# A change to a kernel

A Trainium2 kernel in Tile for eight cores. Each change is traced through the code before it is run; then its result is given, and at the end why.

## The inputs

From the reference program:

~~~python
kernel_name = 'mk_decoder_postln_d1_seqx_r8_4e7def'
~~~

The reference program's inputs, by name, type and shape, before any split over the cores:

~~~text
x: bfloat16 [128, 64, 128]
ctx_1024: bfloat16 [128, 64, 128]
L0_attn_Wq: bfloat16 [128, 128]
L0_attn_bq: bfloat16 [128]
L0_attn_Wk: bfloat16 [128, 128]
L0_attn_bk: bfloat16 [128]
L0_attn_Wv: bfloat16 [128, 128]
L0_attn_bv: bfloat16 [128]
L0_attn_Wg: bfloat16 [128, 128]
L0_attn_bg: bfloat16 [128]
L0_attn_Wo: bfloat16 [128, 128]
L0_attn_bo: bfloat16 [128]
L0_attn_gamma: bfloat16 [128]
L0_attn_beta: bfloat16 [128]
L0_xattn_wq_w: bfloat16 [128, 128]
L0_xattn_wq_b: bfloat16 [128]
L0_xattn_wk_w: bfloat16 [128, 128]
L0_xattn_wk_b: bfloat16 [128]
L0_xattn_wv_w: bfloat16 [128, 128]
L0_xattn_wv_b: bfloat16 [128]
L0_xattn_wo_w: bfloat16 [128, 128]
L0_xattn_wo_b: bfloat16 [128]
L0_ffn_w_qkv: bfloat16 [128, 384]
L0_ffn_w_o: bfloat16 [128, 128]
L0_ffn_g1: bfloat16 [128]
L0_ffn_b1: bfloat16 [128]
L0_ffn_wg: bfloat16 [128, 8]
L0_ffn_w1: bfloat16 [8, 128, 512]
L0_ffn_bb1: bfloat16 [8, 512]
L0_ffn_w2: bfloat16 [8, 512, 128]
L0_ffn_bb2: bfloat16 [8, 128]
L0_ffn_g2: bfloat16 [128]
L0_ffn_b2: bfloat16 [128]
~~~

## The kernel

This version passes the check below.

~~~python
import contextlib
import math
import ml_dtypes
import numpy as np
from concourse import mybir
BF = mybir.dt.bfloat16
F32 = mybir.dt.float32
ACTF = mybir.ActivationFunctionType
ALU = mybir.AluOpType
AX = mybir.AxisListType
NT = 1024
RS8 = 1.0 / math.sqrt(8.0)
ET_ = mybir.EngineType
MANUAL = None
NS = 4
FLAGT = 0.9999
GSETS = [(0, 1, 2), (3,)]
L1ACT = (0, 1)
W = NT // NS
NB = 16 // NS
NTI = 8 // NS
NG = 4 // NS
OFFS = [0, 4, 8, 12]
LNEXP = "natural_log_exp_and_others"
GELU = "gelu_apprx_tanh_and_others"
def input_shard_spec():
    ax = ("core_a", "core_b", "hbm")
    return {"x": (ax, None, None), "ctx_1024": (ax, None, None)}
def tables():
    p = np.arange(128)
    q = np.arange(64)
    ident = np.eye(128)
    cen = np.eye(128) - 1.0 / 128
    ones = np.full((128, 128), 1.0 / 128)
    cmask = (q[None, :] >= (p % 64)[:, None]).astype(np.float64)
    cb = np.concatenate([ident, cen, ones, cmask], axis=1).astype(ml_dtypes.bfloat16)
    pm = ((p[:, None] % 32) // 16 == np.arange(2)[None, :]).astype(np.float64)
    par = ((p[:, None] % 16) // 8 == np.arange(2)[None, :]).astype(np.float64)
    d = q[None, :] - (p % 64)[:, None]
    ret = np.where(d >= 0, np.power(0.99, np.maximum(d, 0)) * RS8, 0.0)
    eps = np.full((128, 1), 1e-5)
    cf = np.concatenate([pm, par, ret, eps, np.eye(128), np.where(d >= 0, 0.0, -1e30)], axis=1).astype(np.float32)
    return cb, cf
def kernel(tc, ins, outs):
    nc = tc.nc
    cb_np, cf_np = tables()
    cb_d = nc.inline_tensor(cb_np, name="cb_tab")
    cf_d = nc.inline_tensor(cf_np, name="cf_tab")
    V, S, T, G, SP = nc.vector, nc.scalar, nc.tensor, nc.gpsimd, nc.sync
    with (
        tc.sbuf_pool(name="const", bufs=1) as cp,
        tc.sbuf_pool(name="act", bufs=1) as ap_,
        tc.sbuf_pool(name="work", bufs=2) as wp,
    ):
        def after(inst, earlier):
            for e in earlier:
                tc.add_manual_dep(inst, e.name, mybir.DependencyInfo(mybir.DependencyClass.NoSync, mybir.DependencyReason.DATA), reason="order")
        acts = []
        def table(name):
            i = S.preload_act_table_set(name)
            after(getattr(i, "ins", i), acts)
            acts.clear()
            return getattr(i, "ins", i)
        def actq(**kw):
            i = S.activation(**kw)
            acts.append(getattr(i, "ins", i))
            return acts[-1]
        S.preload_act_table_set("sigmoid_and_others")
        xin = ap_.tile([128, 8, 128], BF, name="xin")
        cin = ap_.tile([128, 8, 128], BF, name="cin")
        cb = cp.tile([128, cb_np.shape[1]], BF, name="cb")
        cf = cp.tile([128, cf_np.shape[1]], F32, name="cf")
        xv = ins["x"].rearrange("b s d -> (b s) d").rearrange("(t p) d -> p t d", p=128)
        cv = ins["ctx_1024"].rearrange("b s d -> (b s) d").rearrange("(t p) d -> p t d", p=128)
        def wload(eng, key, shape=None, src=None, name=None):
            a = ins[key]
            t = cp.tile(shape or list(a.shape), BF, name=name or key)
            eng.dma_start(out=t[:], in_=src if src is not None else a[:, :])
            return t
        vec1 = ["L0_attn_bg", "L0_attn_bk", "L0_attn_bq"]
        vec2 = ["L0_attn_gamma", "L0_attn_beta", "L0_attn_bo", "L0_xattn_wq_b", "L0_xattn_wk_b", "L0_xattn_wv_b", "L0_xattn_wo_b", "L0_ffn_g1", "L0_ffn_b1"]
        rows1 = cp.tile([32, 128], BF, name="rows1")
        rows2 = cp.tile([32, 128], BF, name="rows2")
        SP.dma_start(out=xin[:, 0:4, :], in_=xv[:, 0:4, :])
        S.dma_start(out=cb[:], in_=cb_d[:, :])
        SP.dma_start(out=xin[:, 4:8, :], in_=xv[:, 4:8, :])
        wk = wload(S, "L0_attn_Wk")
        wq = wload(SP, "L0_attn_Wq")
        S.dma_start(out=cf[:], in_=cf_d[:, :])
        wv = wload(SP, "L0_attn_Wv")
        wg = wload(S, "L0_attn_Wg")
        for i, v in enumerate(vec1):
            G.dma_start(out=rows1[i:i + 1, :], in_=ins[v].rearrange("(o d) -> o d", o=1))
        bvb = cp.tile([128, 128], BF, name="bvb")
        S.dma_start(out=bvb[:], in_=ins["L0_attn_bv"][:].partition_broadcast(128))
        x_wk = wload(SP, "L0_xattn_wk_w")
        x_wv = wload(SP, "L0_xattn_wv_w")
        SP.dma_start(out=cin[:], in_=cv)
        wo = wload(SP, "L0_attn_Wo")
        x_wq = wload(SP, "L0_xattn_wq_w")
        x_wo = wload(SP, "L0_xattn_wo_w")
        for i, v in enumerate(vec2):
            G.dma_start(out=rows2[i:i + 1, :], in_=ins[v].rearrange("(o d) -> o d", o=1))
        f_qkv = wload(SP, "L0_ffn_w_qkv")
        f_wo = wload(SP, "L0_ffn_w_o")
        f_wg = wload(SP, "L0_ffn_wg")
        f_bb2 = wload(SP, "L0_ffn_bb2")
        f_bb1 = wload(SP, "L0_ffn_bb1")
        w1 = wload(SP, "L0_ffn_w1", [128, 8, 512], ins["L0_ffn_w1"].rearrange("e d f -> d e f"))
        w2 = wload(SP, "L0_ffn_w2", [128, 8, 4, 128], ins["L0_ffn_w2"].rearrange("e (p c) d -> p e c d", c=4))
        g2b = cp.tile([128, 128], BF, name="g2b")
        b2b = cp.tile([128, 128], BF, name="b2b")
        for t, k in ((g2b, "L0_ffn_g2"), (b2b, "L0_ffn_b2")):
            SP.dma_start(out=t[:], in_=ins[k][:].partition_broadcast(128))
        ID = cb[:, 0:128]
        CEN = cb[:, 128:256]
        ONE = cb[:, 256:384]
        MSK = cb[:, 384:448]
        PAR = [cf[:, 2 + j:3 + j] for j in range(2)]
        RET = cf[:, 4:68]
        EPS = cf[:, 68:69]
        IDF = cf[:, 69:197]
        neg = cf[:, 197:261]
        vx1 = ap_.tile([128, 16, 8, 32], BF, name="vx1")
        vx2 = ap_.tile([128, 16, 8, 18], BF, name="vx2")
        vx3 = ap_.tile([128, 16, 8, 18], BF, name="vx3")
        V.memset(vx1[:], 0.0)
        for v in (vx2, vx3):
            V.memset(v[:], 0.0)
            for h2 in range(2):
                G.memset(v[64 * h2:64 * h2 + 64, :, :, 9 * h2 + 8:9 * h2 + 9], 1.0)
        mhalf = cp.tile([128, 8], F32, name="mhalf")
        V.memset(mhalf[:], -0.5)
        psum = tc.psum_pool(name="psA", bufs=3)
        pp = psum.__enter__()
        def mi(n=512, dt=F32):
            return pp.tile([128, n], dt, name="mi", tag="mi", bufs=3)
        zcall = pp.tile([128, NT], F32, name="zcall", tag="zcall", bufs=1)
        def zct(st):
            return zcall[:, st * W:(st + 1) * W]
        def sc():
            return pp.tile([128, 512], F32, name="sc", tag="sc", bufs=3)
        def big(name):
            return ap_.tile([128, NT], BF, name=name)
        xT, cT, qT, oT, x1T, x2T, gT, nT, hT = [
            big(n) for n in ("xT", "cT", "qT", "oT", "x1T", "x2T", "gT", "nT", "hT")]
        qm = ap_.tile([128, 2, NT], BF, name="qm")
        kp, k2p = [ap_.tile([128, 16, 2, 64], BF, name=n) for n in ("kp", "k2p")]
        pT = ap_.tile([128, 4, 4, 4, 2, 64], BF, name="pT")
        osb = ap_.tile([128, 8, 128], BF, name="osb")
        rall = ap_.tile([128, 8, 32], F32, name="rall")
        cols1 = cp.tile([128, 32], F32, name="cols1")
        cols2 = cp.tile([128, 32], F32, name="cols2")
        colsb = cp.tile([128, 2, 32], BF, name="colsb")
        mb = cp.tile([128, 2], F32, name="mb")
        bb1c = cp.tile([128, 4, 8], F32, name="bb1c")
        pmw = cp.tile([128, 2, W], BF, name="pmw")
        V.tensor_copy(out=pmw[:], in_=cf[:, 0:2].unsqueeze(2).to_broadcast([128, 2, W]))
        cbias = cp.tile([128, 2], F32, name="cbias")
        woc = cp.tile([128, 128], BF, name="woc")
        fwoc = cp.tile([128, 128], BF, name="fwoc")
        xw = {n: cp.tile([128, 128], BF, name="xw" + n) for n in "qkvo"}
        def col(v):
            if v in vec1:
                i = vec1.index(v)
                return cols1[:, i:i + 1]
            i = vec2.index(v)
            return cols2[:, i:i + 1]
        def colb(v):
            if v in vec1:
                i = vec1.index(v)
                return colsb[:, 0, i:i + 1]
            i = vec2.index(v)
            return colsb[:, 1, i:i + 1]
        def hs(st):
            return slice(st * W, st * W + W)
        def h5(hf):
            return slice(hf * 512, hf * 512 + 512)
        def transpose_in(src, dst, st, ev):
            pt = mi(1024, BF)
            for t in range(NTI):
                T.transpose(pt[:, t * 128:(t + 1) * 128], src[:, st * NTI + t, :], ID)
            ev(dst[:, hs(st)], pt[:, 0:W])
        def vcopy(o, i):
            V.tensor_copy(out=o, in_=i)
        def scopy(o, i):
            S.activation(out=o, in_=i, func=ACTF.Copy)
        def proj(lhsT, rhsT, st):
            pt = mi()
            T.matmul(pt[:, 0:W], lhsT=lhsT, rhs=rhsT[:, hs(st)], start=True, stop=True)
            return pt[:, 0:W]
        def vadd(dst, pt, st, bias):
            if bias is None:
                V.tensor_copy(out=dst[:, hs(st)], in_=pt)
            else:
                V.tensor_scalar(out=dst[:, hs(st)], in0=pt, scalar1=bias, scalar2=None, op0=ALU.add)
        marks = {}
        def kpar(dst, pt, st, bias, dve=False):
            o = dst[:, st * NB:st * NB + NB, :, :]
            pv = pt.rearrange("p (b k) -> p b k", b=NB)
            if bias is None:
                S.activation(out=o[:, :, 0, :], in_=pv, func=ACTF.Copy, scale=PAR[0])
                V.tensor_scalar(out=o[:, :, 1, :], in0=pv, scalar1=PAR[1], scalar2=None, op0=ALU.mult)
            elif dve:
                for h2 in range(2):
                    V.tensor_scalar(out=o[:, :, h2, :], in0=pv, scalar1=bias[0], scalar2=PAR[h2], op0=ALU.add, op1=ALU.mult)
            else:
                S.activation(out=o[:, :, 0, :], in_=pv, func=ACTF.Identity, scale=PAR[0], bias=bias[1])
                V.tensor_scalar(out=o[:, :, 1, :], in0=pv, scalar1=bias[0], scalar2=PAR[1], op0=ALU.add, op1=ALU.mult)
        def qmask(st):
            i = V.tensor_tensor(out=qm[:, :, hs(st)], in0=qT[:, hs(st)].unsqueeze(1).to_broadcast([128, 2, W]), in1=pmw[:], op=ALU.mult)
            marks.setdefault(f"qm{st}", getattr(i, "ins", i))
        def vproj(srcT, wvt, st, g4, bias=None):
            pt = mi()
            pv = pt[:, 0:256].rearrange("p (b a e) -> p b a e", b=4, e=8)
            wr = wvt.rearrange("p (a h e) -> p a h e", h=2, e=8)
            for h2 in range(2):
                o = pv[64 * h2:64 * h2 + 64]
                if bias is not None:
                    br = bias.rearrange("p (a h e) -> p a h e", h=2, e=8)
                    T.matmul(o, lhsT=ONE[:, 0:64], rhs=br[:, :, h2, :].unsqueeze(1).to_broadcast([128, 4, 8, 8]),
                             start=True, stop=False, tile_position=(0, 64 * h2))
                for bi in range(4):
                    b = g4 * 4 + bi
                    T.matmul(o[:, bi], lhsT=srcT[:, b * 64:b * 64 + 64], rhs=wr[:, :, h2, :],
                             start=bias is None, stop=bias is None or bi == 3, tile_position=(0, 64 * h2))
            return pv
        def vevac(pv, vx, g4, w, engs):
            for h2 in range(2):
                r = slice(64 * h2, 64 * h2 + 64)
                engs[h2](vx[r, g4 * 4:g4 * 4 + 4, :, h2 * w:h2 * w + 8], pv[r])
        def groups(st):
            return range(st * NG, st * NG + NG)
        def scores(kp_, g4, gs):
            pts = [sc() for _ in gs]
            for bi in range(4):
                b = g4 * 4 + bi
                for pt, g in zip(pts, gs):
                    r = slice(32 * g, 32 * g + 32)
                    T.matmul(pt[:, bi * 128:(bi + 1) * 128], lhsT=kp_[r, b, :, :], rhs=qm[r, :, b * 64:b * 64 + 64],
                             start=True, stop=True, tile_position=(32 * g, 0))
            return [(g, pt[:].rearrange("p (x q) -> p x q", q=64)) for pt, g in zip(pts, gs)]
        def pdst(g4, g):
            return pT[:, g4, g].rearrange("p b j q -> p (b j) q")
        def plhs(b, pr_):
            return pT[:, b // 4, pr_ // 2, b % 4, pr_ % 2, :]
        def ln_tail(zc, bias, dst, st):
            sq = wp.tile([128, W], BF, name=f"sq{st}")
            if bias is None:
                S.activation(out=sq[:], in_=zc, func=ACTF.Square)
            else:
                S.activation(out=sq[:], in_=zc, func=ACTF.Square, bias=bias)
            yield
            pv = mi()
            T.matmul(pv[:, 0:W], lhsT=ONE, rhs=sq[:], start=True, stop=True)
            lnv = wp.tile([128, W], F32, name=f"lnv{st}")
            S.activation(out=lnv[:], in_=pv[:, 0:W], func=ACTF.Ln, bias=EPS)
            yield
            rs = wp.tile([128, W], F32, name=f"rs{st}")
            actq(out=rs[:], in_=lnv[:], func=ACTF.Exp, scale=-0.5)
            yield
            if bias is None:
                V.tensor_tensor(out=dst[:, hs(st)], in0=zc, in1=rs[:], op=ALU.mult)
            else:
                V.scalar_tensor_tensor(out=dst[:, hs(st)], in0=zc, scalar=bias, in1=rs[:], op0=ALU.add, op1=ALU.mult)
            yield
        def prep1():
            pr = mi(1024, BF)
            T.transpose(pr[:, 0:len(vec1)], rows1[0:len(vec1), :], ID[0:len(vec1), 0:len(vec1)])
            V.tensor_copy(out=cols1[:, 0:len(vec1)], in_=pr[:, 0:len(vec1)])
            V.tensor_copy(out=colsb[:, 0, 0:len(vec1)], in_=pr[:, 0:len(vec1)])
            V.tensor_scalar(out=mb[:, 0:1], in0=col("L0_attn_bk"), scalar1=PAR[0], scalar2=None, op0=ALU.mult)
        def prep_k():
            for nm, src in (("k", x_wk), ("v", x_wv)):
                pt = mi()
                T.matmul(pt[:, 0:128], lhsT=src[:], rhs=ID, start=True, stop=True)
                S.activation(out=xw[nm][:], in_=pt[:, 0:128], func=ACTF.Copy)
            pr = mi(1024, BF)
            T.transpose(pr[:, 0:len(vec2)], rows2[0:len(vec2), :], ID[0:len(vec2), 0:len(vec2)])
            V.tensor_copy(out=cols2[:, 0:len(vec2)], in_=pr[:, 0:len(vec2)])
            V.tensor_copy(out=colsb[:, 1, 0:len(vec2)], in_=pr[:, 0:len(vec2)])
            V.tensor_scalar(out=mb[:, 1:2], in0=col("L0_xattn_wk_b"), scalar1=PAR[0], scalar2=None, op0=ALU.mult)
        def center(src, dst, behind):
            sm = cp.tile([128, 1], F32, name="sm", tag="sm", bufs=2)
            i = V.tensor_reduce(out=sm[:], in_=src[:], axis=AX.X, op=ALU.add)
            after(getattr(i, "ins", i), [marks[behind]])
            V.tensor_scalar(out=sm[:], in0=sm[:], scalar1=1.0 / 128, scalar2=None, op0=ALU.mult)
            V.tensor_scalar(out=dst[:], in0=src[:], scalar1=sm[:], scalar2=None, op0=ALU.subtract)
        def prep_o():
            center(wo, woc, "qm0")
            pt = mi()
            T.matmul(pt[:, 0:1], lhsT=CEN, rhs=colb("L0_attn_bo"), start=True, stop=True)
            V.tensor_copy(out=cbias[:, 0:1], in_=pt[:, 0:1])
        def prep_q():
            pt = mi()
            T.matmul(pt[:, 0:128], lhsT=x_wq[:], rhs=ID, start=True, stop=True)
            S.activation(out=xw["q"][:], in_=pt[:, 0:128], func=ACTF.Copy)
            pt = mi()
            T.matmul(pt[:, 0:128], lhsT=x_wo[:], rhs=CEN, start=True, stop=True)
            S.activation(out=xw["o"][:], in_=pt[:, 0:128], func=ACTF.Copy)
            pt = mi()
            T.matmul(pt[:, 0:1], lhsT=CEN, rhs=colb("L0_xattn_wo_b"), start=True, stop=False)
            T.matmul(pt[:, 0:1], lhsT=xw["o"][:], rhs=colb("L0_xattn_wv_b"), start=False, stop=True)
            V.tensor_copy(out=cbias[:, 1:2], in_=pt[:, 0:1])
        def prep_f():
            center(f_wo, fwoc, "qm1")
            pr = mi(1024, BF)
            for c in range(4):
                T.transpose(pr[:, c * 8:c * 8 + 8], f_bb1[0:8, c::4], ID[0:8, 0:8])
            V.tensor_copy(out=bb1c[:], in_=pr[:, 0:32].rearrange("p (c e) -> p c e", c=4))
        def stage_gate(st):
            pt = proj(wg[:], xT, st)
            actq(out=gT[:, hs(st)], in_=pt, func=ACTF.Sigmoid, bias=col("L0_attn_bg"))
        def ctx_kv(st):
            transpose_in(cin, cT, st, vcopy)
            kpar(k2p, proj(xw["k"][:], cT, st), st, (col("L0_xattn_wk_b"), mb[:, 1:2]))
            yield
            for g4 in groups(st):
                vevac(vproj(cT, xw["v"][:], st, g4), vx2, g4, 9, (scopy, vcopy))
                yield
        def softmax_pv(vx, st, rbase):
            for tp in range(NTI // 2):
                po = mi()
                pov = po[:, 0:288].rearrange("p (t a w) -> p t a w", t=2, a=8)
                for ti in range(2):
                    t = st * NTI + tp * 2 + ti
                    for bb in range(2):
                        b = 2 * t + bb
                        for pr_ in range(8):
                            T.matmul(pov[64 * bb:64 * bb + 64, ti, pr_, :], lhsT=plhs(b, pr_),
                                     rhs=vx[:, b, pr_, :], start=True, stop=True, tile_position=(0, 64 * bb))
                pw = po[:, 0:288].rearrange("p (x w) -> p x w", w=9)
                t0 = st * NTI + tp * 2
                r = rall[:, rbase + t0 // 2, :]
                V.reciprocal(out=r, in_=pw[:, :, 8])
                V.tensor_tensor(out=osb[:, t0:t0 + 2, :].rearrange("p t (h e) -> p (t h) e", e=8),
                                in0=pw[:, :, 0:8], in1=r.unsqueeze(2).to_broadcast([128, 32, 8]), op=ALU.mult)
                yield
            pt = mi(1024, BF)
            for ti in range(NTI):
                T.transpose(pt[:, ti * 128:(ti + 1) * 128], osb[:, st * NTI + ti, :], ID)
            V.tensor_copy(out=oT[:, hs(st)], in_=pt[:, 0:W])
            yield
        def attn_softmax(kp_, vx, st, rbase, causal):
            for g4 in groups(st):
                for gs in GSETS:
                    for g, pt in scores(kp_, g4, gs):
                        o = pdst(g4, g)
                        S.activation(out=o, in_=pt, func=ACTF.Exp, scale=RS8)
                        if causal:
                            (G if g == 0 else V).tensor_tensor(out=o, in0=o, in1=MSK.unsqueeze(1).to_broadcast([128, 8, 64]), op=ALU.mult)
                        yield
            yield from softmax_pv(vx, st, rbase)
        def attn_safe(kp_, vx, st, rbase, causal):
            for g4 in groups(st):
                for g in range(4):
                    ((_, pt),) = scores(kp_, g4, [g])
                    raw = wp.tile([128, 8, 64], F32, name="raw", bufs=1)
                    if causal:
                        V.tensor_tensor(out=raw[:], in0=pt, in1=neg.unsqueeze(1).to_broadcast([128, 8, 64]), op=ALU.add)
                    else:
                        V.tensor_copy(out=raw[:], in_=pt)
                    for bi in range(4):
                        ptt = mi()
                        T.transpose(ptt[:, 0:128], raw[:, 2 * bi:2 * bi + 2, :].rearrange("p x q -> p (x q)"), IDF)
                        mx = wp.tile([128, 2], F32, name="mx", bufs=1)
                        V.tensor_reduce(out=mx[:], in_=ptt[:, 0:128].rearrange("p (h k) -> p h k", h=2), axis=AX.X, op=ALU.max)
                        V.tensor_scalar(out=mx[:], in0=mx[:], scalar1=-RS8, scalar2=None, op0=ALU.mult)
                        pq = wp.tile([128, 128], BF, name="pq", bufs=1)
                        for h2 in range(2):
                            S.activation(out=pq[:, h2 * 64:h2 * 64 + 64], in_=ptt[:, h2 * 64:h2 * 64 + 64], func=ACTF.Exp,
                                         scale=RS8, bias=mx[:, h2:h2 + 1])
                        pb = mi(1024, BF)
                        T.transpose(pb[:, 0:128], pq[:], ID)
                        V.tensor_copy(out=pdst(g4, g)[:, 2 * bi:2 * bi + 2, :], in_=pb[:, 0:128].rearrange("p (x q) -> p x q", x=2))
                    yield
            yield from softmax_pv(vx, st, rbase)
        def stream(st):
            kpar(kp, proj(wk[:], xT, st), st, (col("L0_attn_bk"), mb[:, 0:1]), dve=st == 0)
            vadd(qT, proj(wq[:], xT, st), st, col("L0_attn_bq"))
            yield
            qmask(st)
            for g4 in groups(st):
                vevac(vproj(xT, wv[:], st, g4, bvb[:]), vx1, g4, 8, (scopy, scopy))
            yield
            for g4 in groups(st):
                for gs in GSETS:
                    for g, pt in scores(kp, g4, gs):
                        o = pdst(g4, g)
                        mk = RET.unsqueeze(1).to_broadcast([128, 8, 64])
                        if g in L1ACT:
                            tmp = wp.tile([128, 8, 64], BF, name=f"sraw{st}")
                            S.activation(out=tmp[:], in_=pt, func=ACTF.Copy)
                            G.tensor_tensor(out=o, in0=tmp[:], in1=mk, op=ALU.mult)
                        else:
                            V.tensor_tensor(out=o, in0=pt, in1=mk, op=ALU.mult)
                        yield
            po = mi()
            vf = vx1[:].rearrange("p b (a r) w -> p b a (r w)", r=2)
            for bi in range(NB):
                b = st * NB + bi
                for par in range(2):
                    for a in range(4):
                        T.matmul(po[32 * a:32 * a + 32, bi * 64:bi * 64 + 64], lhsT=vf[:, b, a, 16 * par:16 * par + 32],
                                 rhs=plhs(b, 2 * a + par), start=(par == 0), stop=(par == 1),
                                 tile_position=(0, 32 * a))
            S.activation(out=oT[:, hs(st)], in_=po[:, 0:W], func=ACTF.Copy)
            yield
            zc = zct(st)
            T.matmul(zc, lhsT=CEN, rhs=oT[:, hs(st)], start=True, stop=True)
            yield from ln_tail(zc, None, nT, st)
            V.tensor_scalar(out=nT[:, hs(st)], in0=nT[:, hs(st)], scalar1=col("L0_attn_gamma"), scalar2=col("L0_attn_beta"),
                            op0=ALU.mult, op1=ALU.add)
            V.tensor_tensor(out=nT[:, hs(st)], in0=nT[:, hs(st)], in1=gT[:, hs(st)], op=ALU.mult)
            zc = zct(st)
            T.matmul(zc, lhsT=CEN, rhs=xT[:, hs(st)], start=True, stop=False)
            T.matmul(zc, lhsT=woc[:], rhs=nT[:, hs(st)], start=False, stop=True)
            yield
            yield from ln_tail(zc, cbias[:, 0:1], x1T, st)
            yield from layer2(st, attn_softmax)
            yield from layer3(st, attn_softmax)
        def layer2(st, attn):
            vadd(qT, proj(xw["q"][:], x1T, st), st, col("L0_xattn_wq_b"))
            qmask(st)
            yield
            yield from attn(k2p, vx2, st, 0, False)
            zc = zct(st)
            T.matmul(zc, lhsT=CEN, rhs=x1T[:, hs(st)], start=True, stop=False)
            T.matmul(zc, lhsT=xw["o"][:], rhs=oT[:, hs(st)], start=False, stop=True)
            yield
            yield from ln_tail(zc, cbias[:, 1:2], x2T, st)
        def layer3(st, attn):
            kpar(kp, proj(f_qkv[:, 128:256], x2T, st), st, None)
            vadd(qT, proj(f_qkv[:, 0:128], x2T, st), st, None)
            yield
            qmask(st)
            for g4 in groups(st):
                vevac(vproj(x2T, f_qkv[:, 256:384], st, g4), vx3, g4, 9, (scopy, vcopy))
            yield
            yield from attn(kp, vx3, st, 4, True)
            zc = zct(st)
            T.matmul(zc, lhsT=CEN, rhs=x2T[:, hs(st)], start=True, stop=False)
            T.matmul(zc, lhsT=fwoc[:], rhs=oT[:, hs(st)], start=False, stop=True)
            yield
            yield from ln_tail(zc, None, nT, st)
            V.tensor_scalar(out=hT[:, hs(st)], in0=nT[:, hs(st)], scalar1=col("L0_ffn_g1"), scalar2=col("L0_ffn_b1"),
                            op0=ALU.mult, op1=ALU.add)
            yield
        wr_ = ap_.tile([128, 8, 8], F32, name="wr")
        wT = ap_.tile([8, 8, 128], BF, name="wT")
        GR = [(0, 4), (4, 2), (6, 2)]
        def tcols(t8):
            t0, n = next(g for g in GR if g[0] <= t8 < g[0] + g[1])
            return slice(t0 * 128 + t8 - t0, (t0 + n) * 128, n)
        def router(st):
            pl = px.tile([128, 512], F32, name="pl", tag="px")
            plv = pl[:, 0:32].rearrange("p (t e) -> p t e", e=8)
            for t in range(4):
                T.matmul(plv[:, t, :], lhsT=hT[:, tcols(st * 4 + t)], rhs=f_wg[:], start=True, stop=True)
            lg = wp.tile([128, 4, 8], F32, name="lg")
            ex = wp.tile([128, 4, 8], F32, name="ex")
            mk = wp.tile([128, 4, 8], F32, name="mk")
            s8 = wp.tile([128, 4, 8], F32, name="s8")
            wrb = wp.tile([128, 4, 8], BF, name="wrb")
            sm = wp.tile([128, 4], F32, name="smr")
            s2 = wp.tile([128, 4], F32, name="s2r")
            bc = [128, 4, 8]
            V.tensor_copy(out=lg[:], in_=plv)
            for t in range(4):
                V.max(out=s8[:, t, :], in_=lg[:, t, :])
            V.tensor_tensor(out=mk[:], in0=lg[:], in1=s8[:, :, 1:2].to_broadcast(bc), op=ALU.is_ge)
            V.tensor_tensor(out=ex[:], in0=lg[:], in1=s8[:, :, 0:1].to_broadcast(bc), op=ALU.is_ge)
            V.tensor_tensor(out=sm[:], in0=s8[:, :, 0], in1=s8[:, :, 1], op=ALU.subtract)
            after(actq(out=sm[:], in_=sm[:], func=ACTF.Tanh, scale=0.5), [tg])
            yield
            V.tensor_scalar(out=s2[:], in0=sm[:], scalar1=-0.5, scalar2=0.5, op0=ALU.mult, op1=ALU.add)
            V.tensor_tensor(out=mk[:], in0=mk[:], in1=s2[:].unsqueeze(2).to_broadcast(bc), op=ALU.mult)
            V.tensor_tensor(out=ex[:], in0=ex[:], in1=sm[:].unsqueeze(2).to_broadcast(bc), op=ALU.mult)
            w = wr_[:, st * 4:st * 4 + 4, :]
            V.tensor_tensor(out=w, in0=mk[:], in1=ex[:], op=ALU.add)
            V.tensor_copy(out=wrb[:], in_=w)
            pw8 = px.tile([128, 1024], BF, name="pw8", tag="px")
            for t in range(4):
                T.transpose(pw8[0:8, t * 128:(t + 1) * 128], wrb[:, t, :], ID)
            V.tensor_copy(out=wT[:, st * 4:st * 4 + 4, :], in_=pw8[0:8, 0:512].rearrange("p (t n) -> p t n", t=4))
            yield
        transpose_in(xin, xT, 0, vcopy)
        prep1()
        first = stream(0)
        next(first)
        transpose_in(xin, xT, 1, vcopy)
        stage_gate(0)
        transpose_in(xin, xT, 2, scopy)
        transpose_in(xin, xT, 3, scopy)
        for st in range(1, NS):
            stage_gate(st)
        table(LNEXP)
        def side():
            for _ in range(2 if NS == 4 else 6):
                yield
            prep_k()
            yield
            prep_o()
            yield
            yield from ctx_kv(0)
            prep_q()
            yield
            for st in range(1, NS):
                yield from ctx_kv(st)
            prep_f()
            yield
        gens = [(first if st == 0 else stream(st), OFFS[st]) for st in range(NS)] + [(side(), 0)]
        step = 0
        live = list(gens)
        with (tc.manual_schedule(engines=MANUAL) if MANUAL else contextlib.nullcontext()):
            while live:
                for item in list(live):
                    if step >= item[1] and next(item[0], "end") == "end":
                        live.remove(item)
                step += 1
        okt = wp.tile([128, 256], F32, name="okt", bufs=1)
        okm = wp.tile([128, 1], BF, name="okm", bufs=1)
        flag = wp.tile([1, 1], mybir.dt.int32, name="flag", bufs=1)
        rf = rall[:].rearrange("p a b -> p (a b)")
        V.tensor_scalar(out=okt[:], in0=rf, scalar1=2.0 ** -60, scalar2=None, op0=ALU.is_ge)
        V.scalar_tensor_tensor(out=okt[:], in0=rf, scalar=2.0 ** 60, in1=okt[:], op0=ALU.is_le, op1=ALU.mult)
        V.tensor_reduce(out=okm[:], in_=okt[:], axis=AX.X, op=ALU.min)
        pf = mi()
        T.matmul(pf[0:1, 0:1], lhsT=okm[:], rhs=ONE[:, 0:1], start=True, stop=True)
        V.tensor_scalar(out=flag[:], in0=pf[0:1, 0:1], scalar1=1.0, scalar2=FLAGT, op0=ALU.mult, op1=ALU.is_lt)
        bad = nc.values_load(flag[:], min_val=0, max_val=1)
        with tc.If(bad > 0, preferred_fallthrough_block=False):
            for st in range(NS):
                for layer in (layer2, layer3):
                    for _ in layer(st, attn_safe):
                        pass
        psum.__exit__(None, None, None)
        acc = ap_.tile([128, 8, 128], F32, name="acc")
        xb = ap_.tile([128, 8, 128], BF, name="xb")
        fin = ap_.tile([128, 8, 128], BF, name="fin")
        u = ap_.tile([128, 8, 128], F32, name="u")
        every = [ap_.tile([128, 8, n * 128], BF, name=f"every{i}") for i, (_, n) in enumerate(GR)]
        orow = outs[0].rearrange("b s d -> (b s) d").rearrange("(r n) d -> r n d", r=8)
        with (
            tc.psum_pool(name="psM", bufs=2, reuse_waits="tile") as pm,
            tc.psum_pool(name="psY", bufs=3, reuse_waits="tile") as py_,
            tc.psum_pool(name="psX", bufs=1, reuse_waits="tile") as px,
        ):
            tg = table(GELU)
            def base(st):
                pb = px.tile([128, 512], F32, name="pb", tag="px")
                for ti in range(4):
                    o = pb[:, ti * 128:(ti + 1) * 128]
                    T.matmul(o, lhsT=hT[:, tcols(st * 4 + ti)], rhs=ID, start=True, stop=False)
                    T.matmul(o, lhsT=wT[:, st * 4 + ti, :], rhs=f_bb2[:], start=False, stop=True)
                V.tensor_copy(out=acc[:, st * 4:st * 4 + 4, :], in_=pb[:].rearrange("p (t d) -> p t d", t=4))
            def xbase(st):
                pt = px.tile([128, 1024], BF, name="ptx", tag="px")
                for t in range(4):
                    T.transpose(pt[:, t * 128:(t + 1) * 128], x2T[:, tcols(st * 4 + t)], ID)
                V.tensor_tensor(out=xb[:, st * 4:st * 4 + 4, :], in0=pt[:, 0:512].rearrange("p (t d) -> p t d", t=4),
                                in1=b2b[:].unsqueeze(1).to_broadcast([128, 4, 128]), op=ALU.add)
            def mm1(e, c, lo, hi, h1):
                pt = pm.tile([128, 1024], F32, name="pm", tag="pm")
                for x in range(lo, hi, 512):
                    y = min(x + 512, hi)
                    T.matmul(pt[:, x - lo:y - lo], lhsT=w1[:, e, c::4], rhs=hT[:, x:y], start=True, stop=True)
                actq(out=h1[:, c, lo:hi], in_=pt[:, 0:hi - lo], func=ACTF.Gelu_apprx_tanh, bias=bb1c[:, c, e:e + 1])
                if e == 0:
                    after(acts[-1], [tg])
            def mm2(e, t8, h1, pyt, k):
                o = pyt[:, k * 128:(k + 1) * 128]
                for c in range(4):
                    T.matmul(o, lhsT=h1[:, c, tcols(t8)], rhs=w2[:, e, c, :], start=(c == 0), stop=(c == 3))
            def comb(e, t8, pyt, k):
                V.scalar_tensor_tensor(out=acc[:, t8, :], in0=pyt[:, k * 128:(k + 1) * 128], scalar=wr_[:, t8, e:e + 1],
                                       in1=acc[:, t8, :], op0=ALU.mult, op1=ALU.add)
            def pytile():
                return py_.tile([128, 512], F32, name="py", tag="py")
            st6 = ap_.tile([128, 8, 6], F32, name="st6")
            mv = ap_.tile([128, 2, 8, 2], F32, name="mv")
            rs = ap_.tile([128, 2, 8], F32, name="rs2")
            def stats(src, i, tl):
                for t in tl:
                    V.bn_stats(out=st6[:, t, :], in_=src[:, t, :])
                for t in tl:
                    V.bn_aggr(out=mv[:, i, t, :], in_=st6[:, t, :])
            def rstd(i, tl, act):
                sl = slice(tl[0], tl[-1] + 1)
                if act:
                    after(actq(out=rs[:, i, sl], in_=mv[:, i, sl, 1], func=ACTF.Ln, bias=EPS), [tl_])
                    S.activation(out=rs[:, i, sl], in_=rs[:, i, sl], func=ACTF.Exp, scale=-0.5)
                else:
                    G.tensor_scalar(out=rs[:, i, sl], in0=mv[:, i, sl, 1], scalar1=1e-5, scalar2=None, op0=ALU.add)
                    G.tensor_tensor(out=rs[:, i, sl], in0=rs[:, i, sl], in1=mhalf[:, sl], op=ALU.pow)
            def final(tl, act):
                stats(acc, 0, tl)
                rstd(0, tl, act)
                for t in tl:
                    V.scalar_tensor_tensor(out=u[:, t, :], in0=acc[:, t, :], scalar=mv[:, 0, t, 0:1], in1=g2b[:],
                                           op0=ALU.subtract, op1=ALU.mult)
                yield
                for t in tl:
                    V.scalar_tensor_tensor(out=u[:, t, :], in0=u[:, t, :], scalar=rs[:, 0, t:t + 1], in1=xb[:, t, :],
                                           op0=ALU.mult, op1=ALU.add)
                stats(u, 1, tl)
                rstd(1, tl, act)
                yield
                for t in tl:
                    V.tensor_scalar(out=fin[:, t, :], in0=u[:, t, :], scalar1=mv[:, 1, t, 0:1], scalar2=rs[:, 1, t:t + 1],
                                    op0=ALU.subtract, op1=ALU.mult)
                yield
            def send(g):
                t0, n = GR[g]
                ev = every[g]
                with tc.collective(replica_groups=[list(range(8))], shared_outs=[ev[:]], sems=1) as cc:
                    (recv,) = cc.sems
                    cc.remote_dma_broadcast_einops(ev[:], fin[:, t0:t0 + n, :].rearrange("p t d -> p (t d)"),
                                                   remote_sem=recv, repeat="R p f -> S p R f")
                    cc.wait_inc(recv, 16, acquire=[ev[:]])
                ov = orow[:, t0 * 128:(t0 + n) * 128, :].rearrange("r (p t) d -> p r (t d)", p=128)
                for i in range(2):
                    SP.dma_start(out=ov[:, i * 4:i * 4 + 4], in_=ev[:, i * 4:i * 4 + 4, :])
            units = [(e, 0, 1024) for e in range(5)] + [(e, 0, 512) for e in (5, 6, 7)] + [(e, 512, 1024) for e in (5, 6)] + [(7, 512, 768), (7, 768, 1024)]
            todo = []
            bg = []
            def pairs(e, lo, hi, h1):
                for t in range(lo // 128, hi // 128, 2):
                    yield e, t, h1
            def second(item):
                e, t, h1 = item
                pyt = py_.tile([128, 256], F32, name="py", tag="py")
                for k in range(2):
                    mm2(e, t + k, h1, pyt, k)
                for k in range(2):
                    comb(e, t + k, pyt, k)
            def background():
                for item in list(bg):
                    if next(item, "end") == "end":
                        bg.remove(item)
            def finish(g, act):
                t0, n = GR[g]
                yield from final(list(range(t0, t0 + n)), act)
                send(g)
                yield
            for ui, (e, lo, hi) in enumerate(units):
                h1 = wp.tile([128, 4, 1024], BF, name="h1", tag="h1", bufs=3)
                k = -(-len(todo) // 4)
                for c in range(4):
                    mm1(e, c, lo, hi, h1)
                    if ui == 0 and c == 2:
                        for hf in range(2):
                            for _ in router(hf):
                                pass
                            base(hf)
                    for item in todo[:k]:
                        second(item)
                    todo = todo[k:]
                    if ui == 8 and c == 1:
                        bg.append(finish(0, False))
                    background()
                todo = list(pairs(e, lo, hi, h1))
                if ui == 1:
                    xbase(0)
                    xbase(1)
            tl_ = table(LNEXP)
            for item in todo:
                second(item)
            bg.append(finish(1, True))
            bg.append(finish(2, True))
            while bg:
                background()
~~~

## The check

Each version is built for the chip and then run in the instruction-level simulator with its race detector on. The run must end, and the outputs must be finite and agree with the reference within bounds. A version can fail by a data race, a semaphore race, a deadlock, NaN or inf, wrong values, a read of memory that it has not written, or a refusal by the build. The simulator fills memory that was never written with NaN and refuses most reads of bytes that still belong to an earlier tile. Tile gives a tile its slot at its first write; tiles of one tag take their slots in the order in which the code first writes them, while other ready work may be reordered; a deadlock over slots is found when the kernel is built. The race detector takes semaphore waits and drains, with what follows from them, as order. Queue order serves between TensorE's matmuls and transposes, except in the row-tile case below; on another engine it does not order a compute instruction's write after an earlier compute instruction's read, whatever the distance. It also counts as data races, when nothing orders them, two engines on one PSUM bank and 32-partition quadrant, reads included; two matmuls from different row tiles of one tiling mode into one bank and quadrant; and two Pool instructions in which different Q7 cores both read or both write the same 16 partitions, the cores being counted from each operand's start partition. A wait on an engine's compute instruction covers its earlier compute instructions. Most reads of SBUF or PSUM bytes last written under another tensor's name are refused, padding included.

## Change 1, to the kernel above

~~~diff
--- before.py
+++ after.py
@@ -104,7 +104,6 @@
         f_qkv = wload(SP, "L0_ffn_w_qkv")
         f_wo = wload(SP, "L0_ffn_w_o")
         f_wg = wload(SP, "L0_ffn_wg")
-        f_bb2 = wload(SP, "L0_ffn_bb2")
         f_bb1 = wload(SP, "L0_ffn_bb1")
         w1 = wload(SP, "L0_ffn_w1", [128, 8, 512], ins["L0_ffn_w1"].rearrange("e d f -> d e f"))
         w2 = wload(SP, "L0_ffn_w2", [128, 8, 4, 128], ins["L0_ffn_w2"].rearrange("e (p c) d -> p e c d", c=4))
@@ -304,6 +303,11 @@
             V.tensor_copy(out=cbias[:, 1:2], in_=pt[:, 0:1])
         def prep_f():
             center(f_wo, fwoc, "qm1")
+            i = G.memset(wrb[:], 0.0)
+            after(getattr(i, "ins", i), [marks["qm0"]])
+            i = G.memset(bb2p[:], 0.0)
+            after(getattr(i, "ins", i), [marks["qm0"]])
+            SP.dma_start(out=bb2p[0:8, :], in_=ins["L0_ffn_bb2"][:, :])
             pr = mi(1024, BF)
             for c in range(4):
                 T.transpose(pr[:, c * 8:c * 8 + 8], f_bb1[0:8, c::4], ID[0:8, 0:8])
@@ -447,7 +451,9 @@
                             op0=ALU.mult, op1=ALU.add)
             yield
         wr_ = ap_.tile([128, 8, 8], F32, name="wr")
-        wT = ap_.tile([8, 8, 128], BF, name="wT")
+        wT = ap_.tile([128, 8, 128], BF, name="wT")
+        wrb = ap_.tile([128, 8, 128], BF, name="wrb")
+        bb2p = ap_.tile([128, 128], BF, name="bb2p")
         GR = [(0, 4), (4, 2), (6, 2)]
         def tcols(t8):
             t0, n = next(g for g in GR if g[0] <= t8 < g[0] + g[1])
@@ -461,7 +467,6 @@
             ex = wp.tile([128, 4, 8], F32, name="ex")
             mk = wp.tile([128, 4, 8], F32, name="mk")
             s8 = wp.tile([128, 4, 8], F32, name="s8")
-            wrb = wp.tile([128, 4, 8], BF, name="wrb")
             sm = wp.tile([128, 4], F32, name="smr")
             s2 = wp.tile([128, 4], F32, name="s2r")
             bc = [128, 4, 8]
@@ -478,11 +483,11 @@
             V.tensor_tensor(out=ex[:], in0=ex[:], in1=sm[:].unsqueeze(2).to_broadcast(bc), op=ALU.mult)
             w = wr_[:, st * 4:st * 4 + 4, :]
             V.tensor_tensor(out=w, in0=mk[:], in1=ex[:], op=ALU.add)
-            V.tensor_copy(out=wrb[:], in_=w)
+            V.tensor_copy(out=wrb[:, st * 4:st * 4 + 4, 0:8], in_=w)
             pw8 = px.tile([128, 1024], BF, name="pw8", tag="px")
             for t in range(4):
-                T.transpose(pw8[0:8, t * 128:(t + 1) * 128], wrb[:, t, :], ID)
-            V.tensor_copy(out=wT[:, st * 4:st * 4 + 4, :], in_=pw8[0:8, 0:512].rearrange("p (t n) -> p t n", t=4))
+                T.transpose(pw8[:, t * 128:(t + 1) * 128], wrb[:, st * 4 + t, :], ID)
+            V.tensor_copy(out=wT[:, st * 4:st * 4 + 4, :], in_=pw8[:, 0:512].rearrange("p (t n) -> p t n", t=4))
             yield
         transpose_in(xin, xT, 0, vcopy)
         prep1()
@@ -518,13 +523,18 @@
                     if step >= item[1] and next(item[0], "end") == "end":
                         live.remove(item)
                 step += 1
-        okt = wp.tile([128, 256], F32, name="okt", bufs=1)
+        okt = wp.tile([128, 2, 256], F32, name="okt", bufs=1)
         okm = wp.tile([128, 1], BF, name="okm", bufs=1)
         flag = wp.tile([1, 1], mybir.dt.int32, name="flag", bufs=1)
         rf = rall[:].rearrange("p a b -> p (a b)")
-        V.tensor_scalar(out=okt[:], in0=rf, scalar1=2.0 ** -60, scalar2=None, op0=ALU.is_ge)
-        V.scalar_tensor_tensor(out=okt[:], in0=rf, scalar=2.0 ** 60, in1=okt[:], op0=ALU.is_le, op1=ALU.mult)
-        V.tensor_reduce(out=okm[:], in_=okt[:], axis=AX.X, op=ALU.min)
+        mins = wp.tile([128, 2], F32, name="mins", bufs=1)
+        for k, (eng, lo, hi) in enumerate(((G, 0, 224), (V, 224, 256))):
+            a, b = okt[:, 0, lo:hi], okt[:, 1, lo:hi]
+            eng.tensor_scalar(out=a, in0=rf[:, lo:hi], scalar1=2.0 ** -60, scalar2=None, op0=ALU.is_ge)
+            eng.tensor_scalar(out=b, in0=rf[:, lo:hi], scalar1=2.0 ** 60, scalar2=None, op0=ALU.is_le)
+            eng.tensor_tensor(out=a, in0=a, in1=b, op=ALU.mult)
+            V.tensor_reduce(out=mins[:, k:k + 1], in_=a, axis=AX.X, op=ALU.min)
+        V.tensor_tensor(out=okm[:], in0=mins[:, 0:1], in1=mins[:, 1:2], op=ALU.mult)
         pf = mi()
         T.matmul(pf[0:1, 0:1], lhsT=okm[:], rhs=ONE[:, 0:1], start=True, stop=True)
         V.tensor_scalar(out=flag[:], in0=pf[0:1, 0:1], scalar1=1.0, scalar2=FLAGT, op0=ALU.mult, op1=ALU.is_lt)
@@ -552,7 +562,7 @@
                 for ti in range(4):
                     o = pb[:, ti * 128:(ti + 1) * 128]
                     T.matmul(o, lhsT=hT[:, tcols(st * 4 + ti)], rhs=ID, start=True, stop=False)
-                    T.matmul(o, lhsT=wT[:, st * 4 + ti, :], rhs=f_bb2[:], start=False, stop=True)
+                    T.matmul(o, lhsT=wT[:, st * 4 + ti, :], rhs=bb2p[:], start=False, stop=True)
                 V.tensor_copy(out=acc[:, st * 4:st * 4 + 4, :], in_=pb[:].rearrange("p (t d) -> p t d", t=4))
             def xbase(st):
                 pt = px.tile([128, 1024], BF, name="ptx", tag="px")
@@ -585,10 +595,15 @@
                     V.bn_stats(out=st6[:, t, :], in_=src[:, t, :])
                 for t in tl:
                     V.bn_aggr(out=mv[:, i, t, :], in_=st6[:, t, :])
+            pre = []
+            def lnexp():
+                if not pre:
+                    pre.append(table(LNEXP))
+                return pre[0]
             def rstd(i, tl, act):
                 sl = slice(tl[0], tl[-1] + 1)
                 if act:
-                    after(actq(out=rs[:, i, sl], in_=mv[:, i, sl, 1], func=ACTF.Ln, bias=EPS), [tl_])
+                    after(actq(out=rs[:, i, sl], in_=mv[:, i, sl, 1], func=ACTF.Ln, bias=EPS), [lnexp()])
                     S.activation(out=rs[:, i, sl], in_=rs[:, i, sl], func=ACTF.Exp, scale=-0.5)
                 else:
                     G.tensor_scalar(out=rs[:, i, sl], in0=mv[:, i, sl, 1], scalar1=1e-5, scalar2=None, op0=ALU.add)
@@ -607,7 +622,7 @@
                 rstd(1, tl, act)
                 yield
                 for t in tl:
-                    V.tensor_scalar(out=fin[:, t, :], in0=u[:, t, :], scalar1=mv[:, 1, t, 0:1], scalar2=rs[:, 1, t:t + 1],
+                    (V if act else G).tensor_scalar(out=fin[:, t, :], in0=u[:, t, :], scalar1=mv[:, 1, t, 0:1], scalar2=rs[:, 1, t:t + 1],
                                     op0=ALU.subtract, op1=ALU.mult)
                 yield
             def send(g):
@@ -656,17 +671,17 @@
                     for item in todo[:k]:
                         second(item)
                     todo = todo[k:]
-                    if ui == 8 and c == 1:
+                    if c == 1 and (e, lo) == (5, 512):
                         bg.append(finish(0, False))
+                    if c == 1 and lo == 768:
+                        bg.append(finish(1, True))
                     background()
                 todo = list(pairs(e, lo, hi, h1))
                 if ui == 1:
                     xbase(0)
                     xbase(1)
-            tl_ = table(LNEXP)
             for item in todo:
                 second(item)
-            bg.append(finish(1, True))
             bg.append(finish(2, True))
             while bg:
                 background()
~~~

### Trace

1. The hunks in order.
- The load of `f_bb2` is removed. `prep_f` gains two Pool memsets (`wrb`, `bb2p`) with edges to `marks["qm0"]`, and an SP DMA into `bb2p[0:8, :]`.
- `wT` grows from 8 to 128 partitions. `wrb` moves from the `work` pool to `ap_` as [128, 8, 128] BF. `bb2p` [128, 128] is new.
- In the router, `wrb` is written at `[:, st*4:st*4+4, 0:8]`. The transposes fill all 128 partitions of `pw8`, and `wT` is copied whole.
- The `okt` check is split between Pool (columns 0:224) and VectorE (224:256), with a new tile `mins`.
- `base` uses `bb2p` over K=128.
- `lnexp()` creates the LNEXP table load lazily, and `rstd` uses it in place of `tl_`.
- `fin` for group 0 is computed on Pool.
- `finish(1, True)` starts inside the last unit. `tl_ = table(LNEXP)` is removed.

2. Names in `prep_f`. `wrb` and `bb2p` are assigned after the `def` but before the generator loop first advances `side()`, so the closures resolve. `prep_f` runs at the end of `side()`, and `center(f_wo, fwoc, "qm1")` needs mark "qm1" before the memsets need "qm0". Stream 0 starts at offset 0 and sets "qm0" on its second advance, earlier than any part of `prep_o` that also names it. The marks therefore exist.

3. Bytes of `wrb`, `bb2p` and `wT`. The Pool memset covers all of `wrb`. The router then writes columns 0:8 of tiles 0..3 (st=0) and 4..7 (st=1). The transpose of `wrb[:, st * 4 + t, :]` reads 128 columns: 8 weights and 120 zeros. The result is [128, 128] BF in `pw8`, where 512 bf16 columns are 1024 bytes of one 2 KiB bank. Rows 8..127 of `wT` become zero. `bb2p` is zeroed and then rows 0:8 are loaded; both writes go through Tile's access history, so the DMA follows the memset. The products of rows 8..127 are 0·0. The values of `base` stay the same, and nothing unwritten is read.

4. Space. `wrb` adds 2048 bytes less the old 2×64, `okt` adds 1024, and `mins` is padded small; `bb2p` replaces `f_bb2`. The growth is about 3 KiB. The large items (`h1` 24 KiB, `pT` 16, `w1` and `w2` 16, the nine `big` tiles 18, `every*` 16) leave tens of KiB of room, so this needs no exact sum.

5. The `okt` split. Does a column stay uncovered? 0:224 and 224:256 make 256. `rall` rows 0..3 come from layer 2 (`rbase` 0, `t0 // 2` = 0..3) and rows 4..7 from layer 3, so all 256 columns are written. Pool reads and writes SBUF only, every operand starts at partition 0, and core k stays on its own 16 partitions in each instruction. The in-place `eng.tensor_tensor(out=a, in0=a, in1=b, ...)` has one element mapping. `okm` is the product of two values in {0, 1}, exact in bf16. The flag keeps its meaning.

6. `fin` on Pool. `(V if act else G).tensor_scalar(...)` takes `u`, `mv` and `rs`, all in SBUF, and writes BF in SBUF. `rs` for group 0 is written by Pool on the same partitions, hence by the same cores. The broadcast that reads `fin` gets its dependency from Tile. This access is legal.

7. When does group 1 become complete? Unit 11 is (7, 512, 768) and leaves `todo` with one item, t=4. In unit 12 (7, 768, 1024), k = ceil(1/4) = 1, so that item runs at c=0. At c=1 `lo == 768` holds, `finish(1, True)` is appended, and `background()` advances it at once. All `comb` writes to `acc[:, 4:6, :]` are traced by then, so the early start reads finished sums. Group 0 still starts at unit 8, the first with (5, 512), as before.

8. The Gelu calls for c=2 and c=3 are traced after the LNEXP load. Could they run under the wrong table? The Trainium skill (ScalarE: Activation LUTs) says a back-end pass puts a load before every activation that needs one. A switch costs time, then, rather than values.

9. The first advance of `finish(1, True)` calls `final`, which calls `rstd(0, [4, 5], True)`. Its line is `after(actq(out=rs[:, i, sl], ..., func=ACTF.Ln, bias=EPS), [lnexp()])`. Python evaluates arguments left to right:
- `actq(...)` runs first. It issues the Ln and executes `acts.append(getattr(i, "ins", i))`. `acts` now holds the Gelus since `tg` (and the router's Tanh), through c=1 of unit 12, and this Ln as its last entry.
- `[lnexp()]` runs next. `pre` is empty, since `finish(0, False)` took the Pool branch of `rstd`. So `table(LNEXP)` issues the preload and runs `after(getattr(i, "ins", i), acts)`. The preload receives an edge from every entry of `acts`, the Ln included.
- `acts.clear()` follows, and the preload is returned.
- The outer `after(Ln, [preload])` makes the Ln depend on the preload.

10. Does some line keep the Ln out of `acts` at that moment? `acts` is cleared only in `table`, after its edges are drawn. `actq` appends before it returns. Nothing stands between the two argument evaluations. In the earlier version `tl_ = table(LNEXP)` ran as its own statement before `bg.append(finish(1, True))`, so the preload could not see this Ln. The removed line carried that order.

11. The edges are thus preload after Ln and Ln after preload, both drawn with `tc.add_manual_dep(...)`, both on ScalarE, in straight-line code with no runtime branch. Class `NoSync` emits no semaphore, but the edge still constrains the scheduling order. Neither instruction can become ready before the other is placed. The cycle exists on every schedule, since it is formed while tracing. Later calls find `pre` filled and add only one-way edges.

12. Remaining places. `send(1)` now comes on the first drain round after `finish(2, True)` is appended, and the groups are still sent in the order 0, 1, 2. `st6`, `mv` and `u` are indexed by tile, so groups 1 and 2 do not overlap.

13. Weighing. The zero padding, the split check, the Pool `fin` and the early group 1 all close. The two-instruction cycle between the Ln and its own table preload is certain and arises before any simulation. The forecast is that the build finds instructions waiting on each other: a deadlock. The remaining doubt is whether the builder reports a cyclic manual edge as a refusal instead, or lets a forward edge go.

Verdict before the run: it deadlocks (chance of passing: 7 in 100).

### Result

The version deadlocked.

~~~text
concourse.bass_interp.DeadlockException: Deadlock detected!
Core 0, ins I-4319, InstActivation from kernel.py::65 deadlocked waiting for instruction I-4320, InstLoadActFuncSet from kernel.py::60 to start in instruction I-4319
Core 0, ins I-4320, InstLoadActFuncSet from kernel.py::60 deadlocked waiting for instruction I-4319, InstActivation from kernel.py::65 to start in instruction I-4320
Core 0, ins I-4321, InstActivation from kernel.py::607 deadlocked waiting for instruction I-4319, InstActivation from kernel.py::65 to complete in instruction I-4321
Core 0, ins I-4327, InstTensorScalarPtr from kernel.py::619 deadlocked waiting for instruction I-4321, InstActivation from kernel.py::607 to complete in instruction I-4327
Core 0, ins I-4328, InstTensorScalarPtr from kernel.py::619 deadlocked waiting for instruction I-4321, InstActivation from kernel.py::607 to complete in instruction I-4328
Core 0, ins I-4329, InstBNStats from kernel.py::595 deadlocked waiting for instruction I-4327, InstTensorScalarPtr from kernel.py::619 to complete in instruction I-4329
Core 0, ins I-4330, InstBNStats from kernel.py::595 deadlocked waiting for instruction I-4328, InstTensorScalarPtr from kernel.py::619 to complete in instruction I-4330
Core 0, ins I-4331, InstBNStatsAggregate from kernel.py::597 deadlocked waiting for instruction I-4329, InstBNStats from kernel.py::595 to complete in instruction I-4331
Core 0, ins I-4332, InstBNStatsAggregate from kernel.py::597 deadlocked waiting for instruction I-4330, InstBNStats from kernel.py::595 to complete in instruction I-4332
Core 0, ins I-4333, InstActivation from kernels/tile_
~~~

## Trying a fix

Steps 9 to 11 found this fault: I-4319 is the Ln issued by `actq` (line 65), I-4320 the preload issued by `table` (line 60), each waiting for the other to start. I-4321 (line 607, the Exp) and the lines after it wait downstream; the message is cut.

~~~diff
--- before.py
+++ after.py
@@ -604,5 +604,6 @@
                 sl = slice(tl[0], tl[-1] + 1)
                 if act:
-                    after(actq(out=rs[:, i, sl], in_=mv[:, i, sl, 1], func=ACTF.Ln, bias=EPS), [lnexp()])
+                    loaded = lnexp()
+                    after(actq(out=rs[:, i, sl], in_=mv[:, i, sl, 1], func=ACTF.Ln, bias=EPS), [loaded])
                     S.activation(out=rs[:, i, sl], in_=rs[:, i, sl], func=ACTF.Exp, scale=-0.5)
                 else:
~~~

The preload now takes its edges before the Ln enters `acts`, so only the edge from preload to Ln remains. The lazy load and the early group 1 stay. The new exposure is the last unit: its Gelus for c=2 and c=3 are traced behind the LNEXP load and need their table back. That rests on the inserted loads of step 8. A race in the Pool parts, hidden until now, is a smaller doubt. Chance of passing: 85 in 100.

The patched version passed the check.

The run confirms that creating the preload in its own statement removes the deadlock; the Pool parts, padding and early group 1 raised no error in this check, and the patched version was not run on a chip. The patch cures the fault and gives up no part of the change. The pass does not show on which side of the preload the Gelus of c=2 and c=3 were placed, nor prove each hunk alone.

## Why change 1 failed

Two manual edges in opposite directions between the same two instructions leave no order in which both can be placed. This follows from the code and is confirmed by the message. Before the change, the separate statement `tl_ = table(LNEXP)` protected the Ln: the preload had taken its edges, and `acts` had been cleared, before any `rstd` with `act` true could issue it.

On a chip. The build stops while the instructions are being ordered, so no program exists and nothing reaches a chip.

The trace in hindsight. The forecast was right, and steps 9 to 11 decided it.

Step 7 is false in "Unit 11 is (7, 512, 768)" and "unit 12 (7, 768, 1024)". `units` has 5 + 3 + 2 + 2 = 12 entries, so, counting from 0 as the step's own "unit 8" does, they are units 10 and 11. Step 9 repeats it in "through c=1 of unit 12"; it is unit 11. The finding does not rest on these numbers.

The result settles step 13's doubt: the cyclic edge is neither refused under another name nor dropped, but reported as a deadlock. The patched version keeps the early `finish(1, True)` and both memset edges and passes, so neither was a fault in this check.

To carry over. When a helper that records instructions in a list is called in the same expression as a lazy helper that orders something behind that whole list, follow the argument evaluation order on the first call, and check that the instruction is not already in the list it must come after.
